# Reordered start-up projections and a last-pair tail shared between the scalar and vector engines

A Trainium2 kernel in raw Bass, reviewed for correctness before it was run.

## The reference

~~~python
import numpy as np
import jax
import jax.numpy as jnp
def _softmax(x, axis=-1):
    return jax.nn.softmax(x, axis=axis)
def _gelu(x):
    return jax.nn.gelu(x, approximate=True)
def _silu(x):
    return jax.nn.silu(x)
def _sigmoid(x):
    return jax.nn.sigmoid(x)
def _layernorm(x, axis=-1, eps=1e-05):
    m = jnp.mean(x, axis=axis, keepdims=True)
    v = jnp.var(x, axis=axis, keepdims=True)
    return (x - m) / jnp.sqrt(v + eps)
def _scatter_add(tgt, idx, src, axis=0):
    return tgt.at[idx].add(src)
def _segment_sum(src, seg, n):
    return jax.ops.segment_sum(src, seg, n)
kernel_name = 'mk_rec_standalone_d1_rec_r8_dde62c'
def setup_inputs(seed: int=0):
    np.random.seed(seed)
    _w = jnp.asarray
    def _rec_inputs():
        import jax
        import jax.numpy as jnp
        _rk = jax.random.key(seed)
        r_target_item = -9.80646e-05 + 1.00041 * jax.random.normal(jax.random.fold_in(_rk, 1), (2048, 128), jnp.float32)
        r_history_sequence = -9.97791e-05 + 0.999858 * jax.random.normal(jax.random.fold_in(_rk, 2), (2048, 200, 128), jnp.float32)
        r_mask = jax.random.randint(jax.random.fold_in(_rk, 3), (2048, 200), 0, 2, jnp.int32)
        return (r_target_item, r_history_sequence, r_mask)
    r_target_item, r_history_sequence, r_mask = _rec_inputs()
    def _L0_rec_setup():
        import jax, jax.numpy as jnp
        import numpy as np
        B, S, D = (512, 200, 128)
        A, H = (128, 4)
        HD = A // H
        SCALE = HD ** 0.5
        NEG = -1000000000.0
        key = jax.random.key(seed)
        ks = jax.random.split(key, 7)
        return {'target_item': jax.random.normal(ks[0], (B, D), dtype=jnp.float32), 'history_sequence': jax.random.normal(ks[1], (B, S, D), dtype=jnp.float32), 'mask': jax.random.randint(ks[2], (B, S), 0, 2, dtype=jnp.int32), 'W_q': jax.random.normal(ks[3], (D, A), dtype=jnp.float32) / np.sqrt(D), 'W_k': jax.random.normal(ks[4], (D, A), dtype=jnp.float32) / np.sqrt(D), 'W_v': jax.random.normal(ks[5], (D, A), dtype=jnp.float32) / np.sqrt(D), 'W_o': jax.random.normal(ks[6], (A, D), dtype=jnp.float32) / np.sqrt(A)}
    _L0_rec_all = _L0_rec_setup()
    _L0_rec_in = {k: v for k, v in _L0_rec_all.items() if k in ('W_q', 'W_k', 'W_v', 'W_o')}
    del _L0_rec_all
    return {'r_target_item': r_target_item, 'r_history_sequence': r_history_sequence, 'r_mask': r_mask, 'L0_rec_W_q': _L0_rec_in['W_q'], 'L0_rec_W_k': _L0_rec_in['W_k'], 'L0_rec_W_v': _L0_rec_in['W_v'], 'L0_rec_W_o': _L0_rec_in['W_o']}
def reference(r_target_item, r_history_sequence, r_mask, L0_rec_W_q, L0_rec_W_k, L0_rec_W_v, L0_rec_W_o):
    import jax
    import jax.numpy as jnp
    def _L0_rec_ref(target_item, history_sequence, mask, W_q, W_k, W_v, W_o):
        import jax, jax.numpy as jnp
        import numpy as np
        B, S, D = (512, 200, 128)
        A, H = (128, 4)
        HD = A // H
        SCALE = HD ** 0.5
        NEG = -1000000000.0
        b = target_item.shape[0]
        q = (target_item @ W_q).reshape(b, H, HD)
        k = (history_sequence @ W_k).reshape(b, S, H, HD)
        v = (history_sequence @ W_v).reshape(b, S, H, HD)
        scores = jnp.einsum('bhd,bshd->bhs', q, k) / SCALE
        scores = jnp.where(mask[:, None, :] == 0, NEG, scores)
        attn = jax.nn.softmax(scores, axis=-1)
        out = jnp.einsum('bhs,bshd->bhd', attn, v).reshape(b, A)
        return out @ W_o
    y = _L0_rec_ref(r_target_item, r_history_sequence, r_mask, L0_rec_W_q, L0_rec_W_k, L0_rec_W_v, L0_rec_W_o)
    return y
_drawn_inputs = setup_inputs
def setup_inputs(seed=0):
    import zlib
    import numpy as np
    out = dict(_drawn_inputs(seed))
    spreads = {}
    factors = {}
    for name, (base, spread) in spreads.items():
        noise = np.random.default_rng([zlib.crc32(name.encode()), seed]).standard_normal(out[name].shape)
        drawn = base * np.exp(spread * noise) if base else spread * noise
        out[name] = jnp.asarray(drawn.astype(out[name].dtype))
    for name, factor in factors.items():
        out[name] = (out[name] * factor).astype(out[name].dtype)
    return out
~~~

## The kernel before

This version passed the check below.

~~~python
from contextlib import ExitStack
import concourse.bass as bass
from concourse import mybir
ALU = mybir.AluOpType
ACT = mybir.ActivationFunctionType
AX = mybir.AxisListType
F32 = mybir.dt.float32
I32 = mybir.dt.int32
def target_attention(nc, target_t, history, mask, w_q_t, w_k_t, w_v_t, w_o, out):
    B, S, D = history.shape
    P = 128
    H = 4
    HD = D // H
    Q = 32
    T = 25
    J = S // T
    A = 4
    B4 = 4
    GROUP = A * B4
    PAIR = 2 * GROUP
    NP = B // PAIR
    RING = 3
    SLOTS = 2 * RING
    ROUND = RING * PAIR
    NR = (NP + RING - 1) // RING
    BLOCKS = 3
    PIECES = ((0, 4), (4, 12), (12, T))
    SIGNAL = (0, 0, 1)
    TQ = 7
    BIG = 3e38
    INV_SCALE = float(HD) ** -0.5
    LOOPS = (NP - 1) // RING
    IDLE = (24, 36)
    WARM = 3
    CHUNKS = ((P, 640), (640, 1152), (1152, 1664), (1664, B))
    assert D == P and GROUP * J == P and S == T * J and NP == RING * LOOPS + 1
    history_v = history.rearrange("b (j t) d -> (b j) t d", t=T)
    with ExitStack() as ctx:
        def sb(name, shape, dt=F32):
            return ctx.enter_context(nc.sbuf_tensor(name, shape, dt))
        def ps(name, shape):
            return ctx.enter_context(nc.psum_tensor(name, shape, F32))
        def sem(name):
            return ctx.enter_context(nc.semaphore(name))
        hist = [sb(f"hist{n}", [P, T, D]) for n in range(SLOTS)]
        blocks = [sb(f"blocks{n}", [P, T, 4, Q]) for n in range(BLOCKS)]
        u_pad = [sb(f"u_pad{n}", [P, 2, B4, 4, Q]) for n in range(RING)]
        p_pad = sb("p_pad", [P, T, 2, Q])
        mask_sb = [sb(f"mask{n}", [P, S], I32) for n in range(RING)]
        neg_score = [sb(f"neg_score{n}", [P, S]) for n in range(2)]
        bias = [sb(f"bias{n}", [P, S]) for n in range(2)]
        neg_max = sb("neg_max", [P, 1])
        probs = [sb(f"probs{n}", [P, S]) for n in range(2)]
        probs_t = sb("probs_t", [P, TQ, Q])
        row_sum = [sb(f"row_sum{n}", [P, 1]) for n in range(2)]
        inv_sum = sb("inv_sum", [P, 1])
        weights = sb("weights", [P, TQ * Q])
        ctx_sb = sb("ctx_sb", [P, 2, D])
        ctx_t = sb("ctx_t", [P, H, ROUND])
        out_sb = sb("out_sb", [ROUND, D])
        last_sb = sb("last_sb", [Q, D])
        x_t = sb("x_t", [P, NR * ROUND])
        u_sb = sb("u_sb", [P, H, B])
        w_in = sb("w_in", [P, 4, P])
        w_qk = sb("w_qk", [P, H, P])
        w_vo = sb("w_vo", [P, H, P])
        ident = sb("ident", [P, P])
        own = sb("own", [P, 8])
        place_sel = sb("place_sel", [P, 4, 2, B4, J])
        par_sel = sb("par_sel", [P, 2, Q])
        ps_s = [ps(f"ps_s{n}", [P, 512]) for n in range(RING)]
        ps_c = [ps(f"ps_c{n}", [P, 512]) for n in range(2)]
        ps_p = ps("ps_p", [P, 512])
        ps_u = ps("ps_u", [P, 512])
        ps_y = ps("ps_y", [P, 512])
        qk_loaded = sem("qk_loaded")
        vo_loaded = sem("vo_loaded")
        x_loaded = sem("x_loaded")
        near_loaded = sem("near_loaded")
        far_loaded = sem("far_loaded")
        x_zero = sem("x_zero")
        hist_loaded = [[sem(f"hist_loaded{n}_{h}") for h in range(SIGNAL[-1] + 1)] for n in range(SLOTS)]
        mask_loaded = [sem(f"mask_loaded{n}") for n in range(RING)]
        out_stored = sem("out_stored")
        ident_zero = sem("ident_zero")
        ident_ready = sem("ident_ready")
        u_pad_zero = sem("u_pad_zero")
        weights_zero = sem("weights_zero")
        inv_ready = sem("inv_ready")
        weighted = sem("weighted")
        own_ready = sem("own_ready")
        sel_ready = sem("sel_ready")
        w_qk_done = sem("w_qk_done")
        w_qk_copied = sem("w_qk_copied")
        w_vo_done = sem("w_vo_done")
        w_vo_copied = sem("w_vo_copied")
        u_done = sem("u_done")
        u_copied = sem("u_copied")
        half_done = sem("half_done")
        half_copied = sem("half_copied")
        u_pad_ready = sem("u_pad_ready")
        turned = sem("turned")
        scores_done = sem("scores_done")
        bias_ready = sem("bias_ready")
        max_ready = sem("max_ready")
        exp_done = sem("exp_done")
        probs_turned = sem("probs_turned")
        placed = sem("placed")
        expanded = sem("expanded")
        ctx_done = sem("ctx_done")
        ctx_copied = sem("ctx_copied")
        ctx_t_done = sem("ctx_t_done")
        ctx_t_copied = sem("ctx_t_copied")
        y_done = sem("y_done")
        y_copied = sem("y_copied")
        block = ctx.enter_context(nc.Block())
        def wait(eng, semaphore, count):
            if not isinstance(count, int) or count > 0:
                eng.wait_ge(semaphore, count)
        def rows_of(rnd):
            return min(ROUND, B - rnd * ROUND)
        @block.sync
        def _(sp):
            sp.dma_start(w_in[:, 0, :], w_q_t).then_inc(qk_loaded, 16)
            def load_mask(p):
                wait(sp, bias_ready, p - RING + 1)
                rows = mask[p * Q:(p + 1) * Q, :]
                sp.dma_start(mask_sb[p % RING][:, :],
                             rows.unsqueeze(1).broadcast_to([Q, H, S])).then_inc(mask_loaded[p % RING], 16)
            for p in range(NP):
                for h, (t0, t1) in enumerate(PIECES):
                    for i in range(2):
                        g = 2 * p + i
                        wait(sp, ctx_done, len(PIECES) * (p - RING) + h + 1)
                        sp.dma_start(
                            hist[g % SLOTS][:, t0:t1, :], history_v[g * P:(g + 1) * P, t0:t1, :],
                        ).then_inc(hist_loaded[g % SLOTS][SIGNAL[h]], 16)
                    if p == 0 and h == len(PIECES) - 2:
                        sp.dma_start(x_t[:, P:1152], target_t[:, P:1152]).then_inc(near_loaded, 16)
                if p == 0:
                    load_mask(0)
                    sp.dma_start(x_t[:, 1152:B], target_t[:, 1152:B]).then_inc(far_loaded, 16)
                if p + 1 < NP:
                    load_mask(p + 1)
            sp.wait_ge(out_stored, 16 * NR)
        @block.gpsimd
        def _(pool):
            pool.memset(ident[:, :], 0.0).then_inc(ident_zero, 1)
            pool.wait_ge(ident_zero, 1)
            pool.affine_select(out=ident[:, :], in_=ident[:, :], compare_op=ALU.not_equal, fill=1.0,
                               base=0, pattern=[[-1, P]], channel_multiplier=1).then_inc(ident_ready, 1)
            for pad in u_pad:
                pool.memset(pad[:, :, :, :, :], 0.0).then_inc(u_pad_zero, 1)
            pool.memset(weights[:, :], 0.0).then_inc(weights_zero, 1)
            pool.memset(ctx_sb[:, :, :], 0.0).then_inc(ctx_copied, 2)
            pool.memset(ctx_t[:, :, :], 0.0).then_inc(ctx_t_copied, 1)
            pool.memset(x_t[:, B:NR * ROUND], 0.0).then_inc(x_zero, 1)
            pool.wait_ge(ident_ready, 1)
            for l in range(2):
                pool.tensor_copy(place_sel[:, :, l], ident[:, :].rearrange("p (b x j) -> p x b j", b=B4, x=4),
                                 ).then_inc(sel_ready, 1)
            shares = ident[:, :].rearrange("p (i e r) -> p e i r", i=2, e=2)
            pool.tensor_tensor(par_sel[:, :, :], shares[:, 0], shares[:, 1], ALU.add).then_inc(sel_ready, 1)
            pool.wait_ge(u_pad_zero, RING)
            def spread(p):
                pool.wait_ge(u_copied, p // RING + 1)
                if p >= 4:
                    pool.wait_ge(half_copied, 2 * (1 + (p - 4) // 16))
                wait(pool, scores_done, 2 * (p - RING) + 2)
                source = u_sb[:, :, p * PAIR:(p + 1) * PAIR].rearrange("p h (i a b) -> p a i b h", i=2, a=A)
                for k in range(4):
                    wait(pool, u_pad_ready, 16 * p + 4 * k)
                    for a in range(A):
                        c = (a + k) % 4
                        pad = u_pad[p % RING][Q * a:Q * a + Q, 0, 0, c, H * a:H * a + H]
                        to = bass.AP(pad.tensor, pad.offset,
                                     [list(pad.ap[0]), [16 * Q + 16, 2], [4 * Q, B4], [1, H]])
                        pool.tensor_copy(to, source[Q * c:Q * c + Q, a]).then_inc(u_pad_ready, 1)
            def mask_bias(p):
                pool.wait_ge(mask_loaded[p % RING], 16 * (p // RING + 1))
                pool.tensor_scalar(bias[p % 2][:, :], mask_sb[p % RING][:, :], 0.0, BIG,
                                   ALU.is_equal, ALU.mult).then_inc(bias_ready, 1)
            pool.wait_ge(sel_ready, 3)
            spread(0)
            pool.wait_ge(u_pad_ready, 16)
            mask_bias(0)
            pool.wait_ge(bias_ready, 1)
            spread(1)
            pool.wait_ge(u_pad_ready, 32)
            mask_bias(1)
            for p in range(NP):
                if p + 2 < NP:
                    pool.wait_ge(bias_ready, p + 2)
                    spread(p + 2)
                    pool.wait_ge(u_pad_ready, 16 * p + 48)
                    pool.wait_ge(max_ready, p + 1)
                    mask_bias(p + 2)
                if p % RING == 2 and p > RING:
                    r = p // RING - 1
                    pool.wait_ge(y_copied, r + 1)
                    pool.dma_start(out[r * ROUND:(r + 1) * ROUND, :], out_sb[:, :]).then_inc(out_stored, 16)
            pool.wait_ge(y_copied, NR - 1)
            pool.dma_start(out[(NR - 2) * ROUND:(NR - 1) * ROUND, :], out_sb[:, :]).then_inc(out_stored, 16)
            pool.wait_ge(y_copied, NR)
            pool.dma_start(out[(NR - 1) * ROUND:B, :], last_sb[:, :]).then_inc(out_stored, 16)
        @block.tensor
        def _(pe):
            def combine(r):
                pe.wait_ge(u_copied, r)
                for h in (2, 3):
                    mm = pe.matmul(ps_u[:, h * ROUND:(h + 1) * ROUND], w_qk[:, h, :], x_t[:, bass.ds(r * ROUND, ROUND)],
                                   start=True, stop=True)
                mm.then_inc(u_done, 1)
            def combine_half(k):
                n0, n1 = CHUNKS[k]
                for h in range(2):
                    n = 2 * k + h
                    if 2 <= n < 6:
                        pe.wait_ge(half_copied, n - 1)
                    pe.matmul(of_half[n][:, 0:n1 - n0], w_qk[:, h, :], x_t[:, n0:n1],
                              start=True, stop=True).then_inc(half_done, 1)
            def scores(p, ring, i, released=None):
                pe.wait_ge(turned, 5 * p + i + 4)
                if i == 0:
                    pe.wait_ge(u_pad_ready, 16 * p + 16)
                slot = (2 * ring + i) % BLOCKS
                for c in range(4):
                    for b in range(B4):
                        if released is not None and c == 3 and b == B4 - 1:
                            pe.wait_ge(expanded, released)
                        mm = pe.matmul(
                            ps_s[ring][Q * b:Q * b + Q, 0:S].rearrange("p (t j) -> p t j", j=J),
                            u_pad[ring][:, i, b, c, :],
                            blocks[slot][:, :, c, J * b:J * b + J],
                            start=(i == 0 and c == 0), stop=(i == 1 and c == 3),
                        )
                mm.then_inc(scores_done, 1)
            def place(q):
                pe.wait_ge(probs_turned, q + 1)
                for x in range(4):
                    for alpha in range(2):
                        mm = pe.matmul(
                            ps_p[64 * alpha:64 * alpha + 64, 0:4 * TQ * 16].rearrange(
                                "p (q x i r) -> p x q i r", q=TQ, x=4, i=2)[:, x],
                            place_sel[:, x].rearrange("p l b j -> p (l b j)"),
                            probs_t[:, :, :].rearrange("p q (i l r) -> p l q i r", i=2, l=2)[:, alpha],
                            start=True, stop=True,
                        )
                mm.then_inc(placed, 1)
            def context(ring, piece):
                t0, t1 = PIECES[piece]
                for t in range(t0, t1, 2):
                    for alpha in range(2):
                        rows = slice(64 * alpha, 64 * alpha + 64)
                        for i in range(2):
                            for par in range(min(2, t1 - t)):
                                at = Q * (2 * i + par)
                                mm = pe.matmul(
                                    ps_c[alpha][at:at + Q, 0:D],
                                    p_pad[rows, t + par, i, :],
                                    hist[2 * ring + i][rows, t + par, :],
                                    start=(t == 0), stop=(t + par + 2 >= T),
                                )
                mm.then_inc(ctx_done, 1)
            def turn_context():
                for alpha in range(2):
                    mm = pe.matmul(ps_y[:, 64 * alpha:64 * alpha + 64], ctx_sb[:, alpha, :],
                                   par_sel[:, :, :].rearrange("p i r -> p (i r)"), start=True, stop=True)
                mm.then_inc(ctx_t_done, 1)
            def outputs(q):
                pe.wait_ge(ctx_t_copied, q + 1)
                for h in range(H):
                    mm = pe.matmul(ps_u[0:ROUND, H * ROUND:H * ROUND + D], ctx_t[:, h, :], w_vo[:, h, :],
                                   start=(h == 0), stop=(h == H - 1))
                mm.then_inc(y_done, 1)
            def idle(count):
                for _ in range(count):
                    pe.matmul(ps_p[0:Q, 0:Q], ident[:, 0:Q], ident[:, 0:Q], start=True, stop=True)
            def step(q, ring, r):
                after = (ring + 1) % RING
                place(q)
                pe.wait_ge(ctx_copied, 2 * q + 2)
                turn_context()
                if ring == 0:
                    combine(r + 1)
                if ring == 1:
                    outputs(q - 1)
                scores(q + 1, after, 0)
                scores(q + 1, after, 1, q + 1)
                for piece in range(len(PIECES)):
                    context(ring, piece)
            of_head = (ps_s[0], ps_s[1], ps_s[2], ps_c[0])
            of_half = (ps_y, ps_p, ps_y, ps_p, ps_y, ps_p, ps_c[0], ps_c[1])
            pe.wait_ge(qk_loaded, 32)
            for h in range(H):
                rows = slice(h * HD, (h + 1) * HD)
                pe.matmul(of_head[h][:, 0:P], w_in[rows, 0, :], w_in[rows, 1, :],
                          start=True, stop=True).then_inc(w_qk_done, 1)
            pe.wait_ge(ident_ready, 1)
            idle(IDLE[0])
            pe.wait_ge(w_qk_copied, 4)
            pe.wait_ge(x_loaded, 16)
            for h in range(H):
                mm = pe.matmul(ps_u[:, h * P:(h + 1) * P], w_qk[:, h, :], x_t[:, 0:P], start=True, stop=True)
            mm.then_inc(u_done, 1)
            idle(IDLE[1])
            pe.wait_ge(near_loaded, 16)
            combine_half(0)
            pe.wait_ge(vo_loaded, 32)
            for h in range(H):
                rows = slice(h * HD, (h + 1) * HD)
                pe.matmul(of_head[h][:, P:2 * P], w_in[rows, 2, :], w_in[rows, 3, :],
                          start=True, stop=True).then_inc(w_vo_done, 1)
            pe.wait_ge(w_vo_copied, 4)
            pe.wait_ge(sel_ready, 3)
            pe.wait_ge(x_zero, 1)
            combine_half(1)
            pe.wait_ge(far_loaded, 16)
            combine_half(2)
            scores(0, 0, 0)
            scores(0, 0, 1)
            pe.wait_ge(half_copied, 6)
            combine_half(3)
            with pe.Fori(0, LOOPS) as r:
                step(3 * r, 0, r)
                step(3 * r + 1, 1, r)
                step(3 * r + 2, 2, r)
            place(NP - 1)
            pe.wait_ge(ctx_copied, 2 * NP)
            turn_context()
            pe.wait_ge(ctx_t_copied, NP - 1)
            for _ in range(4 * WARM):
                pe.transpose(ps_s[1][:, 0:P], ident[:, :], ident[:, :])
            pe.wait_ge(expanded, NP)
            for piece in range(len(PIECES)):
                context(0, piece)
            outputs(NP - 1)
            pe.wait_ge(ctx_copied, 2 * NP + 2)
            turn_context()
            pe.wait_ge(ctx_t_copied, NP + 1)
            for h in range(H):
                mm = pe.matmul(ps_p[0:Q, 0:D], ctx_t[:, h, 0:Q], w_vo[:, h, :], start=(h == 0), stop=(h == H - 1))
            mm.then_inc(y_done, 1)
        @block.scalar
        def _(act):
            act.dma_start(w_in[:, 1, :], w_k_t).then_inc(qk_loaded, 16)
            act.dma_start(x_t[:, 0:P], target_t[:, 0:P]).then_inc(x_loaded, 16)
            for n, w in ((2, w_v_t), (3, w_o)):
                act.dma_start(w_in[:, n, :], w).then_inc(vo_loaded, 16)
            def copy_combined(r):
                act.wait_ge(u_done, r + 1)
                n0, n1 = r * ROUND, min(B, (r + 1) * ROUND)
                act.copy(u_sb[:, 2:4, n0:n1],
                         ps_u[:, 0:H * ROUND].rearrange("p (h n) -> p h n", h=H)[:, 2:4, 0:n1 - n0]).then_inc(u_copied, 1)
            def copy_half(k):
                n0, n1 = CHUNKS[k]
                for h in range(2):
                    n = 2 * k + h
                    act.wait_ge(half_done, n + 1)
                    act.copy(u_sb[:, h, n0:n1], of_half[n][:, 0:n1 - n0]).then_inc(half_copied, 1)
            def exponent(p):
                act.wait_ge(max_ready, p + 1)
                act.activation(probs[p % 2][:, :], neg_score[p % 2][:, :], ACT.Exp, bias=neg_max[:, 0:1],
                               scale=-1.0, accum_out=row_sum[p % 2][:, 0:1]).then_inc(exp_done, 1)
            def normalise(p):
                act.wait_ge(inv_ready, p + 1)
                if p == 0:
                    act.wait_ge(weights_zero, 1)
                wait(act, probs_turned, p)
                act.activation(weights[:, 0:S], probs[p % 2][:, :], ACT.Copy,
                               scale=inv_sum[:, 0:1]).then_inc(weighted, 1)
            def expand(p):
                act.wait_ge(placed, p + 1)
                act.wait_ge(own_ready, 1)
                wait(act, ctx_done, len(PIECES) * p)
                source = ps_p[:, 0:T * 16].rearrange("p (n l h) -> p l n h", l=2, h=H)
                for k in range(8):
                    op = act.activation(
                        p_pad[:, :, :, H * k:H * k + H].rearrange("p t i h -> p (t i) h"),
                        source[:, k // 4], ACT.Copy, scale=own[:, k:k + 1])
                op.then_inc(expanded, 1)
            def finish(p):
                act.wait_ge(ctx_done, len(PIECES) * (p + 1))
                act.wait_ge(ctx_t_done, p + 1)
                for alpha in range(2):
                    act.copy(ctx_sb[:, alpha, :], ps_c[alpha][:, 0:D]).then_inc(ctx_copied, 1)
            def copy_context(p):
                act.wait_ge(ctx_t_done, p + 2)
                act.wait_ge(y_done, p // RING + 1)
                at = (p % RING) * PAIR
                act.copy(
                    ctx_t[:, :, at:at + PAIR].rearrange("p h (i l n) -> p i l n h", i=2, l=2),
                    ps_y[:, 0:P].rearrange("p (l i n h) -> p i l n h", l=2, i=2, h=H),
                ).then_inc(ctx_t_copied, 1)
            def store(r):
                act.wait_ge(y_done, r + 2)
                wait(act, out_stored, 16 * r)
                act.copy(out_sb[:, :], ps_u[0:ROUND, H * ROUND:H * ROUND + D]).then_inc(y_copied, 1)
            of_head = (ps_s[0], ps_s[1], ps_s[2], ps_c[0])
            of_half = (ps_y, ps_p, ps_y, ps_p, ps_y, ps_p, ps_c[0], ps_c[1])
            for h in range(H):
                act.wait_ge(w_qk_done, h + 1)
                act.mul(w_qk[:, h, :], of_head[h][:, 0:P], -INV_SCALE).then_inc(w_qk_copied, 1)
            act.wait_ge(u_done, 1)
            act.copy(u_sb[:, :, 0:P], ps_u[:, :].rearrange("p (h n) -> p h n", h=H)).then_inc(u_copied, 1)
            copy_half(0)
            for h in range(H):
                act.wait_ge(w_vo_done, h + 1)
                act.copy(w_vo[:, h, :], of_head[h][:, P:2 * P]).then_inc(w_vo_copied, 1)
            copy_half(1)
            copy_half(2)
            for q in range(NP):
                exponent(q)
                normalise(q)
                if q == 0:
                    copy_half(3)
                if q >= 1:
                    finish(q - 1)
                expand(q)
                if q >= 1:
                    copy_context(q - 1)
                r = q // RING
                if q % RING == 0 and r + 1 < NR:
                    copy_combined(r + 1)
                if q % RING == 1 and r >= 1:
                    store(r - 1)
            finish(NP - 1)
            copy_context(NP - 1)
            store(NR - 2)
            act.wait_ge(y_done, NR + 1)
            act.copy(last_sb[:, :], ps_p[0:Q, 0:D]).then_inc(y_copied, 1)
        @block.vector
        def _(dve):
            dve.wait_ge(ident_ready, 1)
            dve.tensor_reduce(own[:, :], ident[:, :].rearrange("p (l k j) -> p k l j", l=2, k=8),
                              AX.XY, ALU.add).then_inc(own_ready, 1)
            def turn(p, i, half, t0=None, t1=None):
                g = 2 * p + i
                if t0 is None:
                    t0, t1 = ((0, 12), (12, T))[half]
                dve.wait_ge(hist_loaded[g % SLOTS][half], 16 * SIGNAL.count(half) * (g // SLOTS + 1))
                wait(dve, scores_done, g - BLOCKS + 1)
                dve.transpose(
                    blocks[g % BLOCKS][:, t0:t1].rearrange("p t c k -> p (t c k)"),
                    hist[g % SLOTS][:, t0:t1, :].rearrange("p t d -> p (t d)"),
                ).then_inc(turned, 1)
            def maximum(p):
                dve.wait_ge(scores_done, 2 * p + 2)
                dve.wait_ge(bias_ready, p + 1)
                wait(dve, exp_done, p)
                dve.tensor_tensor_reduce(out=neg_score[p % 2][:, :], in0=ps_s[p % RING][:, 0:S],
                                         in1=bias[p % 2][:, :], scale=1.0, scalar=BIG, op0=ALU.add, op1=ALU.min,
                                         accum_out=neg_max[:, 0:1]).then_inc(max_ready, 1)
            def reciprocal(p):
                dve.wait_ge(exp_done, p + 1)
                wait(dve, weighted, p)
                dve.reciprocal(inv_sum[:, :], row_sum[p % 2][:, :]).then_inc(inv_ready, 1)
            def turn_probs(p):
                dve.wait_ge(weighted, p + 1)
                wait(dve, placed, p)
                dve.transpose(probs_t[:, :, :].rearrange("p q r -> p (q r)"), weights[:, :]).then_inc(probs_turned, 1)
            for p in range(NP + 1):
                if p < NP:
                    turn(p, 0, 0)
                if p >= 1:
                    maximum(p - 1)
                if p < NP:
                    turn(p, 1, 0, 0, 6)
                if p >= 1:
                    reciprocal(p - 1)
                if p < NP:
                    turn(p, 1, 0, 6, 12)
                if p >= 1:
                    turn_probs(p - 1)
                if p < NP:
                    turn(p, 0, 1)
                    turn(p, 1, 1)
_INS = ["r_target_item", "r_history_sequence", "r_mask",
        "L0_rec_W_q", "L0_rec_W_k", "L0_rec_W_v", "L0_rec_W_o"]
def kernel(**inputs):
    import numpy as np
    import concourse.bacc as bacc
    from concourse.bass_utils import run_bass_kernel_spmd
    nc = bacc.Bacc("TRN2", target_bir_lowering=False, num_devices=1)
    arrays, args = {}, []
    for name in _INS:
        a = np.asarray(inputs[name])
        if name == "r_mask":
            a = a.reshape(-1, 2, 4, 4, 8, 25).transpose(0, 3, 1, 2, 5, 4).reshape(-1, 200)
        if name in ("r_target_item", "L0_rec_W_q", "L0_rec_W_k", "L0_rec_W_v"):
            a = a.T
        a = np.ascontiguousarray(a)
        arrays[name] = a
        args.append(nc.dram_tensor(name, a.shape, mybir.dt.from_np(a.dtype), kind="ExternalInput").ap())
    out = nc.dram_tensor("out", arrays["r_target_item"].shape[::-1], F32, kind="ExternalOutput").ap()
    target_attention(nc, *args, out)
    return run_bass_kernel_spmd(nc, [arrays], core_ids=[0]).results[0]["out"]
~~~

## The change

The change shortens both ends of the kernel. At the start, SP's part of the target load is cut into three pieces, each with its own semaphore, and the query projections run as soon as their columns land. At the end, the vector engine takes half of the last pair's probability expansion and half of its context copy. The last pair's transposed context goes to a spare part of `w_in`, so it no longer waits for the previous round's output matmul to finish with `ctx_t`.

~~~diff
--- before.py
+++ after.py
@@ -30,9 +30,9 @@
     BIG = 3e38
     INV_SCALE = float(HD) ** -0.5
     LOOPS = (NP - 1) // RING
     IDLE = (24, 36)
-    WARM = 3
+    WARM = 2
     CHUNKS = ((P, 640), (640, 1152), (1152, 1664), (1664, B))
     assert D == P and GROUP * J == P and S == T * J and NP == RING * LOOPS + 1
     history_v = history.rearrange("b (j t) d -> (b j) t d", t=T)
     with ExitStack() as ctx:
@@ -67,8 +67,9 @@
         ident = sb("ident", [P, P])
         own = sb("own", [P, 8])
         place_sel = sb("place_sel", [P, 4, 2, B4, J])
         par_sel = sb("par_sel", [P, 2, Q])
+        last_t = w_in[:, :, 0:Q]
         ps_s = [ps(f"ps_s{n}", [P, 512]) for n in range(RING)]
         ps_c = [ps(f"ps_c{n}", [P, 512]) for n in range(2)]
         ps_p = ps("ps_p", [P, 512])
         ps_u = ps("ps_u", [P, 512])
@@ -76,8 +77,9 @@
         qk_loaded = sem("qk_loaded")
         vo_loaded = sem("vo_loaded")
         x_loaded = sem("x_loaded")
         near_loaded = sem("near_loaded")
+        mid_loaded = sem("mid_loaded")
         far_loaded = sem("far_loaded")
         x_zero = sem("x_zero")
         hist_loaded = [[sem(f"hist_loaded{n}_{h}") for h in range(SIGNAL[-1] + 1)] for n in range(SLOTS)]
         mask_loaded = [sem(f"mask_loaded{n}") for n in range(RING)]
@@ -107,8 +109,9 @@
         probs_turned = sem("probs_turned")
         placed = sem("placed")
         expanded = sem("expanded")
         ctx_done = sem("ctx_done")
+        half_expanded = sem("half_expanded")
         ctx_copied = sem("ctx_copied")
         ctx_t_done = sem("ctx_t_done")
         ctx_t_copied = sem("ctx_t_copied")
         y_done = sem("y_done")
@@ -134,13 +137,15 @@
                         wait(sp, ctx_done, len(PIECES) * (p - RING) + h + 1)
                         sp.dma_start(
                             hist[g % SLOTS][:, t0:t1, :], history_v[g * P:(g + 1) * P, t0:t1, :],
                         ).then_inc(hist_loaded[g % SLOTS][SIGNAL[h]], 16)
-                    if p == 0 and h == len(PIECES) - 2:
+                    if p == 0 and h == 0:
                         sp.dma_start(x_t[:, P:1152], target_t[:, P:1152]).then_inc(near_loaded, 16)
+                    if p == 0 and h == 1:
+                        sp.dma_start(x_t[:, 1152:1664], target_t[:, 1152:1664]).then_inc(mid_loaded, 16)
                 if p == 0:
                     load_mask(0)
-                    sp.dma_start(x_t[:, 1152:B], target_t[:, 1152:B]).then_inc(far_loaded, 16)
+                    sp.dma_start(x_t[:, 1664:B], target_t[:, 1664:B]).then_inc(far_loaded, 16)
                 if p + 1 < NP:
                     load_mask(p + 1)
             sp.wait_ge(out_stored, 16 * NR)
         @block.gpsimd
@@ -305,22 +310,23 @@
             mm.then_inc(u_done, 1)
             idle(IDLE[1])
             pe.wait_ge(near_loaded, 16)
             combine_half(0)
+            combine_half(1)
             pe.wait_ge(vo_loaded, 32)
             for h in range(H):
                 rows = slice(h * HD, (h + 1) * HD)
                 pe.matmul(of_head[h][:, P:2 * P], w_in[rows, 2, :], w_in[rows, 3, :],
                           start=True, stop=True).then_inc(w_vo_done, 1)
+            pe.wait_ge(mid_loaded, 16)
+            combine_half(2)
             pe.wait_ge(w_vo_copied, 4)
             pe.wait_ge(sel_ready, 3)
             pe.wait_ge(x_zero, 1)
-            combine_half(1)
-            pe.wait_ge(far_loaded, 16)
-            combine_half(2)
             scores(0, 0, 0)
             scores(0, 0, 1)
             pe.wait_ge(half_copied, 6)
+            pe.wait_ge(far_loaded, 16)
             combine_half(3)
             with pe.Fori(0, LOOPS) as r:
                 step(3 * r, 0, r)
                 step(3 * r + 1, 1, r)
@@ -331,16 +337,17 @@
             pe.wait_ge(ctx_t_copied, NP - 1)
             for _ in range(4 * WARM):
                 pe.transpose(ps_s[1][:, 0:P], ident[:, :], ident[:, :])
             pe.wait_ge(expanded, NP)
+            pe.wait_ge(half_expanded, 1)
             for piece in range(len(PIECES)):
                 context(0, piece)
-            outputs(NP - 1)
             pe.wait_ge(ctx_copied, 2 * NP + 2)
             turn_context()
+            outputs(NP - 1)
             pe.wait_ge(ctx_t_copied, NP + 1)
             for h in range(H):
-                mm = pe.matmul(ps_p[0:Q, 0:D], ctx_t[:, h, 0:Q], w_vo[:, h, :], start=(h == 0), stop=(h == H - 1))
+                mm = pe.matmul(ps_p[0:Q, 0:D], last_t[:, h, :], w_vo[:, h, :], start=(h == 0), stop=(h == H - 1))
             mm.then_inc(y_done, 1)
         @block.scalar
         def _(act):
             act.dma_start(w_in[:, 1, :], w_k_t).then_inc(qk_loaded, 16)
@@ -373,9 +380,9 @@
                 act.wait_ge(placed, p + 1)
                 act.wait_ge(own_ready, 1)
                 wait(act, ctx_done, len(PIECES) * p)
                 source = ps_p[:, 0:T * 16].rearrange("p (n l h) -> p l n h", l=2, h=H)
-                for k in range(8):
+                for k in range(8 if p < NP - 1 else 4):
                     op = act.activation(
                         p_pad[:, :, :, H * k:H * k + H].rearrange("p t i h -> p (t i) h"),
                         source[:, k // 4], ACT.Copy, scale=own[:, k:k + 1])
                 op.then_inc(expanded, 1)
@@ -403,12 +410,12 @@
                 act.mul(w_qk[:, h, :], of_head[h][:, 0:P], -INV_SCALE).then_inc(w_qk_copied, 1)
             act.wait_ge(u_done, 1)
             act.copy(u_sb[:, :, 0:P], ps_u[:, :].rearrange("p (h n) -> p h n", h=H)).then_inc(u_copied, 1)
             copy_half(0)
+            copy_half(1)
             for h in range(H):
                 act.wait_ge(w_vo_done, h + 1)
                 act.copy(w_vo[:, h, :], of_head[h][:, P:2 * P]).then_inc(w_vo_copied, 1)
-            copy_half(1)
             copy_half(2)
             for q in range(NP):
                 exponent(q)
                 normalise(q)
@@ -423,10 +430,14 @@
                 if q % RING == 0 and r + 1 < NR:
                     copy_combined(r + 1)
                 if q % RING == 1 and r >= 1:
                     store(r - 1)
-            finish(NP - 1)
-            copy_context(NP - 1)
+            act.wait_ge(ctx_done, len(PIECES) * NP)
+            act.wait_ge(ctx_t_done, NP)
+            act.copy(ctx_sb[:, 0, :], ps_c[0][:, 0:D]).then_inc(ctx_copied, 1)
+            act.wait_ge(ctx_t_done, NP + 1)
+            act.copy(last_t.rearrange("p h (i l n) -> p i l n h", i=2, l=2),
+                     ps_y[:, 0:P].rearrange("p (l i n h) -> p i l n h", l=2, i=2, h=H)).then_inc(ctx_t_copied, 1)
             store(NR - 2)
             act.wait_ge(y_done, NR + 1)
             act.copy(last_sb[:, :], ps_p[0:Q, 0:D]).then_inc(y_copied, 1)
         @block.vector
@@ -474,8 +485,18 @@
                     turn_probs(p - 1)
                 if p < NP:
                     turn(p, 0, 1)
                     turn(p, 1, 1)
+            dve.wait_ge(placed, NP)
+            dve.wait_ge(ctx_done, len(PIECES) * (NP - 1))
+            source = ps_p[:, 0:T * 16].rearrange("p (n l h) -> p l n h", l=2, h=H)
+            for k in range(4, 8):
+                op = dve.tensor_scalar(p_pad[:, :, :, H * k:H * k + H].rearrange("p t i h -> p (t i) h"),
+                                       source[:, k // 4], own[:, k:k + 1], None, ALU.mult)
+            op.then_inc(half_expanded, 1)
+            dve.wait_ge(ctx_done, len(PIECES) * NP)
+            dve.wait_ge(ctx_t_done, NP)
+            dve.tensor_copy(ctx_sb[:, 1, :], ps_c[1][:, 0:D]).then_inc(ctx_copied, 1)
 _INS = ["r_target_item", "r_history_sequence", "r_mask",
         "L0_rec_W_q", "L0_rec_W_k", "L0_rec_W_v", "L0_rec_W_o"]
 def kernel(**inputs):
     import numpy as np
~~~

## The check

The check is the build for the chip, then a run in the instruction-level simulator with its race detector on. The run must end, and the outputs must be finite and agree with the reference within bounds. The ways it can end:

A. it passes
B. a data race: two accesses to the same memory (SBUF, PSUM or DRAM) that nothing orders, a PSUM bank conflict among them
C. a semaphore race: a wait that different increments can meet, or an increment or clear that is not ordered with a wait and can change what the wait sees
D. deadlock or hang: instructions wait on each other for ever, whether the build finds the cycle, the simulator stops, or the run times out
E. NaN or inf turns up in an output or on the way
F. wrong values: finite, but they differ from the reference by more than the check allows
G. a read of memory that was never written or still holds another tile's data, or an access out of bounds
H. the build refuses the kernel: no space, an operand or instruction that the hardware rules do not allow, or a check of the builder such as low-precision accumulation
I. the chip stops the program with an error

## The review, before the run

Constants: NP = 64, NR = 22, LOOPS = 21, and three context pieces per pair.

**Start-up loads.** `near_loaded` covers columns 128:1152 (chunks 0 and 1), `mid_loaded` covers 1152:1664 (chunk 2), and `far_loaded` covers 1664:2048 (chunk 3). PE waits for each before the matching `combine_half`. The in-loop `combine` runs after all three and after `x_zero`. SP issues all three in its p = 0 pass, which has no blocking wait. Safe.

**Start-up banks.** `of_half` alternates `ps_y` and `ps_p`. For n = 2..5 PE waits `half_copied` ≥ n-1, which is exactly the copy of the previous user. ACT now runs `copy_half(0)`, `copy_half(1)`, the `w_vo` copies, then `copy_half(2)`, matching PE's order, so there is no cycle. `scores(0, ...)` still follows `w_vo_copied` 4. `combine_half(3)` into `ps_c` follows both that and `half_copied` 6. Pool's `half_copied` thresholds still meet chunks in order 0..3. Safe.

**`last_t` over `w_in`.** PE's last reads of `w_in` raise `w_vo_done` to 4, and ACT waited for that long before the tail. Shapes match the old `ctx_t` copy, with 2 × 2 × 8 columns for each of 4 heads. Safe.

**Tail counts.**
- `ctx_copied`: 2 from the memset, 126 from `finish(0..62)`, 1 from ACT and 1 from DVE make 130 = `2 * NP + 2`. Both late increments follow `ctx_t_done` 64, so they cannot satisfy the earlier wait for 128, and the wait for 130 needs both.
- `ctx_t_copied`: 1 + 63 + 1 = 65 = NP + 1.
- `y_done`: 21 + 1 + 1 = 23 = NR + 1.
- `ctx_done`: 192.
- `placed` and `expanded`: 64 each.

No wait is left unmet.

**`ps_y` reuse.** The last `turn_context` now precedes `outputs(NP - 1)`. ACT's final `ctx_copied` increment follows `copy_context(62)` in program order, as in the steady loop. Safe.

**`p_pad`.** ACT writes columns 0:16 and DVE writes 16:32 of every (t, i), so the bytes are disjoint. The earlier version already left interleaved accesses unordered on `u_sb` between Pool and ACT. Both writers follow `ctx_done` 189, and PE waits for `expanded` 64 and `half_expanded` 1. Safe.

**`own`.** DVE wrote it at the start. The chain `own_ready`, ACT, `expanded`, PE, `ctx_done` leads back to DVE. Safe.

**`ctx_sb`.** The halves are disjoint and come from `ps_c[0]` and `ps_c[1]`, which are separate banks. Both writers follow `ctx_t_done` 64. Safe.

**Operands and numerics.** `tensor_scalar` with an fp32 pointer scalar and `None` is ordinary. Multiplying by `own` equals ACT's scaled Copy. All 32 `p_pad` columns are written, so no NaN is read.

**Least trusted place: `ps_p` during the last expansion.** `ps_p` is `[P, 512]` fp32, exactly one 2 KiB bank. ACT's `expand(63)` reads `source[:, 0]` after `act.wait_ge(placed, p + 1)`. DVE reads `source[:, 1]` after `dve.wait_ge(placed, NP)` and `ctx_done` 189.

Both streams cover all 128 partitions, hence every quadrant, and interleave four columns at a time. Each is four instructions of 200 elements, released by the same `placed` increment. No semaphore runs between ACT and DVE here; `expanded` and `half_expanded` only reach PE.

The Trainium skill's "PSUM — Partial Sum Buffer" page says two engines on one bank and quadrant collide even when both only read, and at disjoint columns. The old kernel always kept ACT and DVE on different banks or ordered. It also put row-tiled matmuls in separate banks (`of_head`, `ps_c[alpha]`).

Ordering the DVE half after `expanded` 64 would close this, as would splitting by partition quadrant instead of by `k`. The remaining doubt is whether the race detector counts two reads as a bank conflict. If it does not, everything else passes.

Chances: A 42, B 49, C 2, D 2, E 1, F 1, G 1, H 1, I 1.

Forecast: B

## The result

The version failed with a data race.

~~~text
PsumBankConflict: PSUM bank conflict (core 0): DVE READ(ps_p) and the earlier Activation READ(ps_p) both use PSUM bank 5, partitions 0-31, and nothing orders them: the earlier instruction is Activation instruction #883 and engine DVE is only synchronized with Activation instructions through #880. Two engines may not access one 2048-byte PSUM bank within the same 32-partition quadrant at the same time, reads included and whether or not their bytes overlap (here partitions 0-127 on Activation and 0-127 on DVE): the bank is one single-ported RAM per partition and the hardware does not arbitrate. On trn2 the NEFF runs to completion and NRT reports TRAINIUM_NC_ERROR_TYPE_PSUM_COLLISION (NRT_EXEC_COMPLETED_WITH_ERR, code 1004), a colliding read can return corrupted data and a colliding Activation or DVE write is mostly dropped; measured for every pairing of a PE write, an Activation read or write and a DVE read or write in one block, clean across quadrants and across banks. Order the two with a semaphore wait, or put them on different banks. (neuron-cc's scheduler fences such pairs, in a pass concourse does not run; Tile serializes the accesses to each PSUM bank.)
Prior Instruction I-5157 : ACT Activation wait:S[ctx_done]>=189 out=[dt.float32@p_pad_set:[[1600, 128], [32, 50], [1, 4]]] in=[dt.float32@ps_p_set:[[512, 128], [8, 50], [1, 4]], 0, dt.float32@own_set:[[8, 128], [1, 1]], 0] func=ActivationFunctionType.Copy 
Current Instruction I-6770 : DVE TensorScalarPtr wait:S[ctx_done]>=189 out=[dt.float32@p_pad_set+16:[[1600, 128], [32, 50], [1, 4]]] in=[dt.float32@ps_p_set+4:[[512, 128], [8, 50], [1, 4]], dt.float32@own_set+4:[[8, 128], [1, 1]]] op0=AluOpType.mult reverse0=False op1=AluOpType.bypass reverse1=False apply_transpose=False is_tensor_scalar_addr=False is_scalar_tensor_tensor=False is_tensor_tensor_scan=False negate_second_output=False 
~~~

## The repair

A later version passed the same check. Against the failing version:

~~~diff
--- before.py
+++ after.py
@@ -72,6 +72,7 @@
         ps_s = [ps(f"ps_s{n}", [P, 512]) for n in range(RING)]
         ps_c = [ps(f"ps_c{n}", [P, 512]) for n in range(2)]
         ps_p = ps("ps_p", [P, 512])
+        of_last = (ps_p, ps_s[2])
         ps_u = ps("ps_u", [P, 512])
         ps_y = ps("ps_y", [P, 512])
         qk_loaded = sem("qk_loaded")
@@ -331,7 +332,18 @@
                 step(3 * r, 0, r)
                 step(3 * r + 1, 1, r)
                 step(3 * r + 2, 2, r)
-            place(NP - 1)
+            pe.wait_ge(probs_turned, NP)
+            for l in range(2):
+                for x in range(4):
+                    for alpha in range(2):
+                        mm = pe.matmul(
+                            of_last[l][64 * alpha:64 * alpha + 64, 0:4 * TQ * 8].rearrange(
+                                "p (q x i h) -> p x q i h", q=TQ, x=4, i=2)[:, x],
+                            place_sel[:, x].rearrange("p l b j -> p (l b j)"),
+                            probs_t[:, :, :].rearrange("p q (i m l h) -> p m l q i h", i=2, m=2, l=2)[:, alpha, l],
+                            start=True, stop=True,
+                        )
+                mm.then_inc(placed, 1)
             pe.wait_ge(ctx_copied, 2 * NP)
             turn_context()
             pe.wait_ge(ctx_t_copied, NP - 1)
@@ -380,11 +392,13 @@
                 act.wait_ge(placed, p + 1)
                 act.wait_ge(own_ready, 1)
                 wait(act, ctx_done, len(PIECES) * p)
+                last = p == NP - 1
                 source = ps_p[:, 0:T * 16].rearrange("p (n l h) -> p l n h", l=2, h=H)
-                for k in range(8 if p < NP - 1 else 4):
+                of_even = ps_p[:, 0:T * 8].rearrange("p (n h) -> p n h", h=H)
+                for k in range(4 if last else 8):
                     op = act.activation(
                         p_pad[:, :, :, H * k:H * k + H].rearrange("p t i h -> p (t i) h"),
-                        source[:, k // 4], ACT.Copy, scale=own[:, k:k + 1])
+                        of_even if last else source[:, k // 4], ACT.Copy, scale=own[:, k:k + 1])
                 op.then_inc(expanded, 1)
             def finish(p):
                 act.wait_ge(ctx_done, len(PIECES) * (p + 1))
@@ -486,12 +500,12 @@
                 if p < NP:
                     turn(p, 0, 1)
                     turn(p, 1, 1)
-            dve.wait_ge(placed, NP)
+            dve.wait_ge(placed, NP + 1)
             dve.wait_ge(ctx_done, len(PIECES) * (NP - 1))
-            source = ps_p[:, 0:T * 16].rearrange("p (n l h) -> p l n h", l=2, h=H)
             for k in range(4, 8):
                 op = dve.tensor_scalar(p_pad[:, :, :, H * k:H * k + H].rearrange("p t i h -> p (t i) h"),
-                                       source[:, k // 4], own[:, k:k + 1], None, ALU.mult)
+                                       of_last[1][:, 0:T * 8].rearrange("p (n h) -> p n h", h=H),
+                                       own[:, k:k + 1], None, ALU.mult)
             op.then_inc(half_expanded, 1)
             dve.wait_ge(ctx_done, len(PIECES) * NP)
             dve.wait_ge(ctx_t_done, NP)
~~~

## Which parts matter

Each of these was run through the same check:

- only the part of the repair at lines 75 to 75 (from `ps_u = ps("ps_u", [P, 512])`) of the failing version: failed with a data race, as before
- only the part of the repair at lines 383 to 387 (from `source = ps_p[:, 0:T * 16].rearrange("p (n l h) -> p l n h", l=2, h=H)`) of the failing version: failed with a data race, as before
- the repair without its part at lines 334 to 334 (from `place(NP - 1)`) of the failing version: deadlocked ("DeadlockException: Deadlock detected! / simulate(): machine quiescent with 40 timeline(s) still parked — deadlock: /   core 0 I-2774: parked on SemWait { wait: SyncWait { sync_type: semaphore, id: 154, ant_name: Some("y_copied"), wait_mode: sem_ge_imm, wait_value: Some(21), wait_reg: None }, receive_overhead_ns: 8 }")
- the repair without its part at lines 383 to 387 (from `source = ps_p[:, 0:T * 16].rearrange("p (n l h) -> p l n h", l=2, h=H)`) of the failing version: gave wrong values ("output 0 (2048, 128): relative error 1.069e-01 (under 2e-2 is asked for); farthest at (2034, 26): 0.683877170085907 for -0.23946069180965424")
- the repair without its part at lines 489 to 494 (from `dve.wait_ge(placed, NP)`) of the failing version: failed with a data race, as before

## Why

The fault is in the last pair's expansion, which the change splits between ACT and DVE. Both halves read `ps_p`. It is declared `[P, 512]` in fp32, which is one 2048-byte bank, and counting the `ps(...)` declarations from 0 (three `ps_s`, two `ps_c`) makes it the tool's bank 5.

ACT, in `expand(NP - 1)`, runs k = 0..3 on `source[:, 0]` after `act.wait_ge(placed, p + 1)`, which is 64. DVE runs k = 4..7 on `source[:, k // 4]`, that is `source[:, 1]`, after `dve.wait_ge(placed, NP)`, also 64. Both also wait for `ctx_done` 189. The column sets are disjoint, at offsets 0 and 4 in steps of 8, but every instruction covers partitions 0-127 of the one bank.

The same `place(NP - 1)` releases both engines, and no semaphore runs between them afterwards. `expanded` and `half_expanded` are waited for only by PE.

The two printed instructions are the first of each half. ACT's has `own` offset 0, so k = 0. DVE's has `own_set+4` and `p_pad_set+16`, so k = 4. DVE's newest knowledge of ACT comes from `dve.wait_ge(weighted, p + 1)` at 64, set by `normalise(63)`. If waits are not numbered, the two `finish(62)` copies and then the k = 0 activation follow it. That fits #880 against #883.

The repair has the last pair's placement write the two `l` halves to `of_last = (ps_p, ps_s[2])`. ACT keeps `ps_p` and DVE reads `ps_s[2]`. That bank is free: pair 63 scores into `ps_s[0]`, the warm-up transposes use `ps_s[1]`, and pair 62's use of `ps_s[2]` ended before `probs_turned` reached 64. The engines no longer share a bank, so this is a cure and not a silenced check.

The runs of parts show what each piece does:

- **DVE part (lines 489 to 494).** Without it the race remains, because DVE still reads `ps_p`. This part takes DVE off the shared bank. Its `placed` threshold of `NP + 1` makes DVE wait for the second half's matmuls.
- **Placement part (line 334).** It fills `ps_s[2]` and makes the 65th increment of `placed`. Without it, in code order, PE's `place(NP - 1)` raises `placed` only to 64, and later in the file `dve.wait_ge(placed, NP + 1)` asks for 65, which no instruction supplies. So `half_expanded` is never raised, PE does not reach the last `context`, and ACT does not reach `store(NR - 2)`. Pool's `pool.wait_ge(y_copied, NR - 1)`, which asks for 21, matches the timeline the message prints.
- **ACT part (lines 383 to 387).** Alone it leaves the race. Without it the values are wrong, farthest at row 2034, inside the last pair's rows 2016 to 2047. That run no longer reported the conflict, so this part only follows the packed layout of `ps_p`.
- **The declaration at line 75.** Alone it changes nothing. It supplies the name `of_last`, which the placement and DVE parts use.

The reordered projections, `mid_loaded`, `last_t`, the split `ctx_sb` copy (from `ps_c[0]` and `ps_c[1]`, two banks) and `WARM = 2` are all kept in the repaired version, which passed. They have nothing to do with the fault.

Making DVE wait for `expanded` at `NP` before its half would also order the two engines, at the price of the overlap (not run). The message names one pair and one quadrant. The evidence does not show how many of the other pairs would have been reported.

## On a chip

Yes, if the two streams overlap in time. The tool message and the Trainium skill's "PSUM — Partial Sum Buffer" page both say that two engines reading one bank in the same quadrant collide even at disjoint columns: the run completes with status 1004 and reads can return wrong data, here the last pair's probabilities. No run on a chip is shown for this kernel.

## The review in hindsight

The forecast was right, and so was the cause. The deciding step was to treat the read side of the split separately from its write side. `p_pad` was closed by disjoint bytes, but for `ps_p` the review asked about bank and quadrant. It saw that both streams "cover all 128 partitions, hence every quadrant" and are "released by the same `placed` increment", and then that "No semaphore runs between ACT and DVE here". The tool's message gives the same partitions, 0-127 on both engines, and says that nothing orders the two reads; it does not name `placed`.

It kept 42 for a pass on one doubt, "whether the race detector counts two reads as a bank conflict". The detector does count them; the message says "reads included".

Of its two remedies, ordering DVE after `expanded` and splitting by quadrant, neither was run. The repair used a third, a second bank.

The counts it found safe (`ctx_copied` 130, `ctx_t_copied` 65, `y_done` 23) agree with the repaired version, which kept those waits and passed.

## What to carry to other kernels

When work on one PSUM tile is split between ACT and DVE, disjoint columns are not enough, even if both only read. Check the bank and the 32-partition quadrants of each operand, and look for a chain of semaphore waits that leads from one engine's access to the other's; a shared release from PE is not one. If there is none, order them or give each engine its own bank. When the producer is split over two banks, move the consumers' layouts and semaphore thresholds with it: raising DVE's threshold without splitting the placement gave a deadlock in one run above, and leaving ACT's layout behind gave wrong values in another.
